# A change to a kernel

A Trainium2 kernel in raw Bass. Each change is traced through the code before it is run; then its result is given, and at the end why.

## The inputs

From the reference program:

~~~python
kernel_name = 'mk_rec_standalone_d1_rec_r8_a6d737'
_drawn_inputs = setup_inputs
def setup_inputs(seed: int=0):
    np.random.seed(seed)
    _w = jnp.asarray
    def _rec_inputs():
        import jax
        import jax.numpy as jnp
        _rk = jax.random.key(seed)
        r_x = -0.000112629 + 1.00026 * jax.random.normal(jax.random.fold_in(_rk, 1), (1024, 50, 300), jnp.float32)
        r_label_embedding = -1.64977e-06 + 0.999867 * jax.random.normal(jax.random.fold_in(_rk, 2), (1024, 200, 300), jnp.float32)
        return (r_x, r_label_embedding)
    r_x, r_label_embedding = _rec_inputs()
    def _L0_rec_setup():
        import jax, jax.numpy as jnp
        import numpy as np
        E, U, C, T, N, B, K = (300, 300, 4, 8, 50, 512, 200)
        P = E * (E - 1) // 2
        PAD = jnp.float32(-2 ** 32 + 1)
        def _attn_pool(x, mask, w_a, b_a, w_b):
            score = jnp.exp((x @ w_a + b_a) @ w_b)
            score = jnp.where(mask == 0, PAD, score)
            p = jax.nn.softmax(score, axis=1)
            return jnp.einsum('bne,bn->be', x, p[..., 0])
        key = jax.random.key(seed)
        ks = jax.random.split(key, 20)
        s = 0.02
        return {'x': jax.random.normal(ks[0], (B, N, E), jnp.float32), 'label_embedding': jax.random.normal(ks[1], (B, K, U), jnp.float32), 'w1': jax.random.normal(ks[2], (E, T), jnp.float32) * s, 'b1': jnp.zeros((T,), jnp.float32), 'w2': jax.random.normal(ks[3], (T, 1), jnp.float32) * s, 'w3': jax.random.normal(ks[4], (E, T), jnp.float32) * s, 'b3': jnp.zeros((T,), jnp.float32), 'w4': jax.random.normal(ks[5], (T, 1), jnp.float32) * s, 'w5': jax.random.normal(ks[6], (2 * E, E), jnp.float32) * s, 'b5': jnp.zeros((E,), jnp.float32), 'w6': jax.random.normal(ks[7], (E, E), jnp.float32) * s, 'b6': jnp.zeros((E,), jnp.float32), 'w7': jax.random.normal(ks[8], (P, E), jnp.float32) * s, 'b7': jnp.zeros((E,), jnp.float32), 'w8': jax.random.normal(ks[9], (2 * E, U), jnp.float32) * s, 'b8': jnp.zeros((U,), jnp.float32), 'v': jax.random.uniform(ks[10], (E, C), jnp.float32)}
    _L0_rec_all = _L0_rec_setup()
    _L0_rec_in = {k: v for k, v in _L0_rec_all.items() if k in ('w1', 'b1', 'w2', 'w3', 'b3', 'w4', 'w5', 'b5', 'w6', 'b6', 'w7', 'b7', 'w8', 'b8', 'v')}
    del _L0_rec_all
    return {'r_x': r_x, 'r_label_embedding': r_label_embedding, 'L0_rec_w1': _L0_rec_in['w1'], 'L0_rec_b1': _L0_rec_in['b1'], 'L0_rec_w2': _L0_rec_in['w2'], 'L0_rec_w3': _L0_rec_in['w3'], 'L0_rec_b3': _L0_rec_in['b3'], 'L0_rec_w4': _L0_rec_in['w4'], 'L0_rec_w5': _L0_rec_in['w5'], 'L0_rec_b5': _L0_rec_in['b5'], 'L0_rec_w6': _L0_rec_in['w6'], 'L0_rec_b6': _L0_rec_in['b6'], 'L0_rec_w7': _L0_rec_in['w7'], 'L0_rec_b7': _L0_rec_in['b7'], 'L0_rec_w8': _L0_rec_in['w8'], 'L0_rec_b8': _L0_rec_in['b8'], 'L0_rec_v': _L0_rec_in['v']}
def setup_inputs(seed=0):
    import zlib
    import numpy as np
    out = dict(_drawn_inputs(seed))
    spreads = {'L0_rec_b1': (0.0, 0.8),
     'L0_rec_b3': (0.0, 0.8),
     'L0_rec_b5': (0.0, 0.1),
     'L0_rec_b6': (0.0, 0.1),
     'L0_rec_b7': (0.0, 0.1),
     'L0_rec_b8': (0.0, 0.1)}
    factors = {'L0_rec_w1': 8.0, 'L0_rec_w2': 8.0, 'L0_rec_w3': 8.0, 'L0_rec_w4': 8.0}
    for name, (base, spread) in spreads.items():
        noise = np.random.default_rng([zlib.crc32(name.encode()), seed]).standard_normal(out[name].shape)
        drawn = base * np.exp(spread * noise) if base else spread * noise
        out[name] = jnp.asarray(drawn.astype(out[name].dtype))
    for name, factor in factors.items():
        out[name] = (out[name] * factor).astype(out[name].dtype)
    return out
~~~

## The kernel

This version passes the check below. Parts that the changes do not touch are left out, as marked.

~~~python
from contextlib import ExitStack
import concourse.bass as bass
import numpy as np
from concourse import mybir
F32 = mybir.dt.float32
U32 = mybir.dt.uint32
BF16 = mybir.dt.bfloat16
ALU = mybir.AluOpType
ACT = mybir.ActivationFunctionType
AX = mybir.AxisListType
P = 128
E = 300
PAD = float(-2 ** 32 + 1)
REST = E - 2 * P
FOLD = 8
QUAD = 4
# ... lines 17 to 47 left out
def tile_rows():
# ... lines 49 to 54 left out
    for i in range(7):
        q = p % REST
        own.append((2 * P + q, 2 * P + (q + 3 * i + 1 + p // REST) % REST))
    left, right = np.full(P, -1), np.full(P, -1)
    for r in range(4):
        for j in range(7):
            left[7 * r + j] = 2 * P + 40 + r
            right[7 * r + j] = 2 * P + (40 + r + 3 * j + 3) % REST
# ... lines 63 to 65 left out
    for left, buf, j0, n in UNITS:
        kind, k = KINDS[buf]
        for j in range(j0, j0 + n):
            if left == "own":
                tiles.append(own[sum(CUSTOM[:k]) + j])
# ... lines 71 to 75 left out
LAST_ROWS = 50
UNITS, KINDS = unit_table()
BUFS = len(KINDS)
NU = len(UNITS)
SHORT = next(k for k, u in enumerate(UNITS) if KINDS[u[1]] == ("own", 4))
FIRST_USE = [min(k for k, u in enumerate(UNITS) if u[1] == b) for b in range(BUFS)]
LAST_USE = [max(k for k, u in enumerate(UNITS) if u[1] == b) for b in range(BUFS)]
NT = sum(u[3] for u in UNITS)
UNIT_TILE = [sum(u[3] for u in UNITS[:k]) for k in range(NU + 1)]
def rec_kernel(nc, x, label, w13, w24, w5, w6t, w8, bcols, b8, w7p, vleft, vright, out):
    B, N, _ = x.shape
    K = label.shape[1]
    HID = w24.shape[0]
    VC = vleft.shape[1] // NT
    CHUNKS = [(c * P, min(P, E - c * P)) for c in range((E + P - 1) // P)]
    NCH = len(CHUNKS)
    NBT = B // P
    NS = 2 * NBT
    UB = P // FOLD
    M = 2 * UB
    PARTS = P // 2 // UB
    T = N // FOLD
    TT = PARTS * T
    XROWS = 2 * TT
    XSLOTS = 9
    LR = 5
    LC = K // LR
    LSLOTS = 13
    ROUNDS = [1 << k for k in range(FOLD.bit_length() - 1)]
    SSLOTS = 3
    CSLOTS = 4
    WSLOTS = 3
    WUNITS = 2
    NWB = (NU + WUNITS - 1) // WUNITS
    AHEAD = 2
    WCOLS = WUNITS * QUAD * E
    SHIFT = FIRST_USE[KINDS.index(("A", 5))]
    BEGIN = [NU * (b // 2) + SHIFT * (b % 2) for b in range(NBT)]
    END = [p + NU for p in BEGIN]
    POS = END[-1]
    def live(p):
        return [b for b in range(NBT) if BEGIN[b] <= p < END[b]]
    def live_at(n):
        return live(NU * (n // BUFS) + FIRST_USE[n % BUFS])
    def folded(p):
        n = UNITS[p % NU][3]
        return 0 if len(live(p)) == 2 or n == 1 else min(2, n - 1)
    BLOCKS = [(c, k) for c in range(-(-POS // NU)) for k in range(NWB) if c * NU + k * WUNITS < POS]
    FROM = [c * NU + k * WUNITS for c, k in BLOCKS]
    LAST = [min(c * NU + min((k + 1) * WUNITS, NU), POS) - 1 for c, k in BLOCKS]
# ... lines 126 to 156 stand in the diff
    for q in range(START, POS):
        done = 0
        for b in range(NBT - 1):
            steps = range(END[b] + LATER, END[b + 1] + LATER if b < NBT - 2 else POS)
            share = [1 if any(a <= k < z for a, z in DOTS) else 2 for k in steps]
            rows = K if b < NBT - 2 else EARLY_ROWS
            done += rows * sum(w for k, w in zip(steps, share) if k <= q) // sum(share)
        LABELS_BY[q] = done
    TAIL_CHUNKS = (NBT * K - LABELS_BY[POS - 1]) // LR
    STOP = POS + TAIL_CHUNKS
# ... lines 167 to 172 left out
    X_WIDE_DONE, X_DONE = DOTS[WIDE - 1][1] + L_FREE, DOTS[NS - 1][1] + L_FREE
    L_WIDE = next(n for n in range(2 * NARROW, NBT * LC, NARROW) if L_END[n - 1 - NARROW] >= X_DONE - 1)
    L_SLOT = [n % NARROW if n < L_WIDE else (n - L_WIDE + NARROW) % LSLOTS for n in range(NBT * LC)]
# ... lines 176 to 181 left out
    def x_free(s):
        return 0 if s == 1 else DOTS[s][1] + X_FREE
    def labels_by(q):
        return LABELS_BY[min(q, STOP - 1)]
    def released(n):
        return (l_summed if SHARED[n] else l_used), sum(SHARED[k] == SHARED[n] for k in range(n + 1))
    ctx = ExitStack()
    with ctx:
        def sb(name, shape, dt=F32):
            return ctx.enter_context(nc.sbuf_tensor(name, shape, dt))
        def sem(name):
            return ctx.enter_context(nc.semaphore(name))
        def sems(name, n):
            return [sem(f"{name}{k}") for k in range(n)]
        stream = sb("stream", [P, max(XSLOTS * T, LSLOTS * LR) * E])
        xring = stream[:, 0:XSLOTS * T * E].rearrange("p (k t e) -> p k t e", k=XSLOTS, t=T)
        lring = stream[:, 0:LSLOTS * LR * E].rearrange("p (k r e) -> p k r e", k=LSLOTS, r=LR)
        wring = sb("wring", [P, WSLOTS, WCOLS])
        sring = sb("sring", [P, SSLOTS, 2, QUAD, P])
        cring = sb("cring", [P, CSLOTS, 2, QUAD, P])
        NAMES = ("A", "B") + LEFTS
        lefts = sb("lefts", [P, (len(NAMES) * 4 + 2) * P])
        hC = sb("hC", [P, 4, P])
        poolT = sb("poolT", [P, NCH, 2, P])
# ... lines 206 to 209 left out
        wts = sb("wts", [P, TT, 2, UB])
        out8 = sb("out8", [P, 4, E])
        score = sb("score", [P, 2, K])
        w5sb = sb("w5sb", [P, 2 * NCH, E])
        w68 = sb("w68", [P, 2, E])
        w8b = sb("w8b", [P, 2, E])
        wlast = sb("wlast", [P, E])
        ubc = sb("ubc", [P, 2, E + 1])
        onehot = sb("onehot", [P, UB])
        both = sb("both", [P, 2, UB])
        headmask = sb("headmask", [P, 2])
        den = sb("den", [P, 2, 2])
        denjunk = sb("denjunk", [P, 2])
        ident = sb("ident", [P, P])
        b8row = sb("b8row", [1, E])
        lastone = sb("lastone", [1, REST + 1])
        bcol = sb("bcol", [P, 3, NCH])
        gcol = sb("gcol", [P, NT])
        small = sb("small", [P, 3, 2, 3 * TT + 3 * PARTS])
        junk = sb("junk", [P, 2, 2, E], BF16)
        absjunk = sb("absjunk", [P, 2, E], BF16)
        absum = sb("absum", [P, 3, TT])
        masked = sb("masked", [P, 3, TT])
        padv = sb("padv", [P, 1])
        tick = sb("tick", [P, 1])
        cspace = cring[:].rearrange("p s h j l -> p (s h j l)")
        w1T = cspace[0:HID, 0:2 * E + 2].rearrange("p (k e) -> p k e", k=2)
        w2sb = sb("w2sb", [HID, 2])
# ... lines 238 to 245 stand in the diff
                 for b in range(NBT)]
        A0, B0, C0 = 0, A_ROWS, A_ROWS + B_ROWS
# ... lines 248 to 253 stand in the diff
        consts = sem("consts")
# ... lines 255 to 260 stand in the diff
        s_in = sems("s_in", SSLOTS)
        lefta_in = sems("lefta_in", NBT)
        leftb_in = sems("leftb_in", NBT)
        w7_in = sems("w7_in", WSLOTS)
        dots_done = sem("dots_done")
        abs_done = sem("abs_done")
        exp_done = sem("exp_done")
        link = sem("link")
        max_done = sem("max_done")
        prob_raw = sem("prob_raw")
        den_done = sem("den_done")
        wts_done = sem("wts_done")
        x_used = sem("x_used")
        pool_out = sem("pool_out")
# ... lines 275 to 281 stand in the diff
        d_stored = sems("d_stored", NBT)
        c_ready = sem("c_ready")
        c_used = sem("c_used")
        w7_ready = sem("w7_ready")
        f7_out = sem("f7_out")
        out8_ready = sem("out8_ready")
        l_used = sem("l_used")
        l_product = sem("l_product")
        l_summed = sem("l_summed")
        out_stored = sems("out_stored", 2)
        dots = [small[:, k, :, 0:TT] for k in range(3)]
        expo = [small[:, k, :, TT:2 * TT] for k in range(3)]
        prob = [small[:, k, :, 2 * TT:3 * TT] for k in range(3)]
        maxi = [small[:, k, :, 3 * TT:3 * TT + PARTS] for k in range(3)]
        maxo = [small[:, k, :, 3 * TT + PARTS:3 * TT + 2 * PARTS] for k in range(3)]
        part = [small[:, k, :, 3 * TT + 2 * PARTS:3 * TT + 3 * PARTS] for k in range(3)]
        by_part = lambda a: a.rearrange("p h (j t) -> p h j t", t=T)
        x_v = x.rearrange("(s b) (f t) e -> s (b f) t e", b=UB, f=FOLD)
# ... lines 300 to 303 left out
        def left_of(name, b):
            return lefts[:, left_at(name, b):left_at(name, b) + P]
        block = ctx.enter_context(nc.Block())
        @block.sync
        def _(sp):
            def rows_in(dst, src, s):
                full = E // P
                sp.dma_start(dst[:, 0:full, :], src[0:full * P, :].rearrange("(c p) n -> p c n", p=P)).then_inc(s, 16)
                sp.dma_start(dst[0:E - full * P, full, :], src[full * P:E, :]).then_inc(s, 16)
            def x_load(n):
                if X_BEFORE[n] is not None:
                    sp.wait_ge(x_used, X_BEFORE[n] // PARTS + 1)
                sp.dma_start(xring[:, X_SLOT[n]], x_v[n]).then_inc(x_in[X_SLOT[n]], 16)
            def l_load(n):
                if L_BEFORE[n] is not None:
                    sp.wait_ge(*released(L_BEFORE[n]))
                else:
                    sp.wait_ge(x_used, WIDE if n < NARROW else NS)
                sp.dma_start(lring[:, L_SLOT[n]], label_v[n // LC, :, n % LC]).then_inc(l_in[L_SLOT[n]], 16)
            def turned(b, row, pitch, rows, tiles):
                return bass.AP(hrows[b].tensor, row * P, [[P, rows], [pitch * P, tiles], [1, P]])
            def left_load(b):
                if b >= 4:
                    sp.wait_ge(c_ready, END[b - 4])
                sp.wait_ge(a_stored[b], 16 * 2)
                for name in ("A32", "A64"):
                    row = A0 + int(name[1:])
                    sp.dma_start(left_of(name, b), hrows[b][row:row + P]).then_inc(lefta_in[b], 16)
                sp.wait_ge(bc_stored[b], 16 * 4)
                for name in ("B32", "B64", "B96"):
                    row = B0 + int(name[1:])
                    sp.dma_start(left_of(name, b), hrows[b][row:row + P]).then_inc(leftb_in[b], 16)
                four = bass.AP(hrows[b].tensor, C0 * P, [[0, 4], [P, 32], [1, P]])
                sp.dma_start(left_of("C", b), four).then_inc(leftb_in[b], 16)
            def s_load(n):
                kind, own = KINDS[n % BUFS]
                s = s_in[n % SSLOTS]
                for b in live_at(n):
                    tiles = sring[:, n % SSLOTS, b % 2]
                    sp.wait_ge(a_stored[b], 16 * 2)
                    if kind != "A":
                        sp.wait_ge(bc_stored[b], 16 * 4)
                    if kind == "D":
                        sp.wait_ge(d_stored[b], 16 * 2)
                    if kind in ("A", "B", "D"):
                        row = {"A": A0, "B": B0, "D": D0}[kind] + QUAD * own
                        src = bass.AP(hrows[b].tensor, row * P, [[P, P], [1, QUAD * P]])
                        sp.dma_start(tiles.rearrange("p j l -> p (j l)"), src).then_inc(s, 16)
                        continue
                    for side in range(2):
                        j0, ni = 2 * side, CUSTOM[own]
                        if own == 4:
                            for r in range(4):
                                row = C0 + 40 + r + (0 if side else 3)
                                src = bass.AP(hrows[b].tensor, row * P, [[0 if side else 3 * P, 7], [1, P]])
                                sp.dma_start(tiles[7 * r:7 * r + 7, j0, :], src).then_inc(s, 16)
                            row = C0 + (0 if side else 22)
                            sp.dma_start(tiles[28:LAST_ROWS, j0, :], hrows[b][row:row + 22]).then_inc(s, 16)
                            continue
                        if own == 0:
                            half = 0 if side else 64
                            sp.dma_start(tiles[0:64, j0, :], hrows[b][A0 + half:A0 + half + 64]).then_inc(s, 16)
                            sp.dma_start(tiles[64:P, j0, :], hrows[b][B0 + half:B0 + half + 64]).then_inc(s, 16)
                            j0, ni = j0 + 1, 1
                        i0 = max(0, 2 * own - 1)
                        for k, (r0, r1) in enumerate(((0, REST), (REST, 2 * REST), (2 * REST, P))):
                            src = turned(b, C0, 0, r1 - r0, ni) if side else turned(b, C0 + 3 * i0 + 1 + k, 3, r1 - r0, ni)
                            sp.dma_start(tiles[r0:r1, j0:j0 + ni, :], src).then_inc(s, 16)
            sp.dma_start(w1T, w13.rearrange("h (k e) -> h k e", k=2)).then_inc(setup_in, 16)
            sp.dma_start(w2sb[:], w24).then_inc(setup_in, 16)
            for n in range(XSLOTS):
                x_load(n)
            rows_in(w5sb[:, 0:NCH], w5[0:E, :], w_in)
            rows_in(w5sb[:, NCH:2 * NCH], w5[E:2 * E, :], w_in)
# ... lines 378 to 384 stand in the diff
            for q in range(START, STOP):
                if q == 0:
                    s_load(0)
                    left_load(0)
                    s_load(1)
                for n in [n for n in range(XSLOTS, NS * PARTS) if x_free(X_BEFORE[n] // PARTS) == q]:
                    x_load(n)
                if q == 0:
                    for n in range(2, SSLOTS):
                        s_load(n)
                if 0 <= q < POS:
                    for n in BUFFERS:
                        if NU * (n // BUFS) + LAST_USE[n % BUFS] == q and n + SSLOTS in BUFFERS:
                            sp.wait_ge(c_ready, q + 1)
# ... lines 399 to 401 left out
                            left_load(b)
                for n in [n for n in range(NBT * LC) if L_LOAD[n] == q]:
                    l_load(n)
        @block.gpsimd
        def _(pool):
            ki = [0]
            def step(ins):
                ki[0] += 1
                ins.then_inc(consts, 1)
                pool.wait_ge(consts, ki[0])
# ... lines 412 to 417 stand in the diff
                dst = bass.AP(hrows[b].tensor, row * P, [[P, n], [n * P, times], [1, P]])
                pool.dma_start(dst, src.unsqueeze(1).to_broadcast([n, times, P])).then_inc(s, 16)
                row += n * times
                pool.dma_start(hrows[b][row:row + rest], src[0:rest]).then_inc(s, 16)
            def rows_out(b):
                pool.wait_ge(h_ready, b + 1)
                hB = left_of("B", b)
                pool.dma_start(hrows[b][B0:B0 + P], hB).then_inc(bc_stored[b], 16)
                pool.dma_start(hrows[b][B0 + P:B0 + B_ROWS], hB[0:B_ROWS - P]).then_inc(bc_stored[b], 16)
                again(b, C0, hC[0:REST, b % 4, :], bc_stored[b])
                again(b, D0, hC[32:REST, b % 4, :], d_stored[b])
# ... lines 429 to 441 left out
        def _(pe):
            ops = [0]
            def side_bank():
                ops[0] += 1
                if ops[0] > 2:
                    pe.wait_ge(side_ev, ops[0] - 2)
                return side[(ops[0] - 1) % 2]
            def turn(src):
                dst = side_bank()
                for c, (o, n) in enumerate(CHUNKS):
                    mm = pe.transpose(dst[0:n, c * P:(c + 1) * P], src[:, o:o + n], ident[:])
                mm.then_inc(side_mm, 1)
            def pool_rows(s):
# ... lines 455 to 460 stand in the diff
                        pe.matmul(dst[j * M:(j + 1) * M, 0:E], wts[:, j * T + t].rearrange("p h b -> p (h b)"),
                                  xring[:, X_SLOT[s * PARTS + j], t, :], start=(t == 0), stop=(t == T - 1))
                for j in range(PARTS):
                    mm = pe.matmul(dst[j * M:(j + 1) * M, E:E + 2], both[:].rearrange("p h b -> p (h b)"),
                                   part[s % 3][:, :, j], start=True, stop=True)
                mm.then_inc(x_used, 1)
            def mix(b):
                pe.wait_ge(side_ev, ops[0])
                dst = side_bank()
                for q in range(2 * NCH):
                    nk = CHUNKS[q % NCH][1]
                    mm = pe.matmul(dst[:, 0:E], poolT[0:nk, q % NCH, q // NCH, :], w5sb[0:nk, q, :],
                                   start=(q == 0), stop=(q == 2 * NCH - 1))
# ... lines 474 to 480 stand in the diff
                        n += 1
                        pe.matmul(dst[0:n, 0:E], lastone[:], b8row[:], start=True, stop=False)
                    for c, (_, nk) in enumerate(CHUNKS):
                        mm = pe.matmul(dst[0:n, 0:E], w6T[0:nk, c, o:o + n], w8a[0:nk, c, :],
                                       start=(c == 0 and n <= P and o + n <= E), stop=(c == NCH - 1))
                    mm.then_inc(side_mm, 1)
            def unit(p):
                _, _, j0, n = UNITS[p % NU]
                n_block = BLOCK_OF[p]
                for b in live(p):
# ... lines 491 to 494 left out
                if folded(p):
                    pe.wait_ge(w7_in[n_block % WSLOTS], 16 * (n_block // WSLOTS + 1))
                first = UNIT_TILE[FROM[n_block] % NU]
                for j in range(n):
                    t = UNIT_TILE[p % NU] + j
                    rows = P if p % NU != SHORT else LAST_ROWS
                    w = wring[0:rows, n_block % WSLOTS, (t - first) * E:(t - first + 1) * E]
                    for b in live(p):
                        mm = pe.matmul(acc[b % 4][:, 0:E], cring[0:rows, p % CSLOTS, b % 2, j0 + j, :], w,
                                       start=(p == BEGIN[b] and j == 0), stop=(p == END[b] - 1 and j == n - 1))
                mm.then_inc(c_used, 1)
            def out8_all(b):
                pe.wait_ge(side_ev, ops[0])
                dst = side_bank()
                pe.matmul(dst[:, 0:E], left_of("A", b), w68[:, 0, :], start=True, stop=False)
                pe.matmul(dst[:, 0:E], left_of("B", b), w68[:, 1, :], start=False, stop=False)
                for c in range(2):
                    pe.matmul(dst[:, 0:E], f7T[:, c, :], w8b[:, c, :], start=False, stop=False)
# ... lines 513 to 532 stand in the diff
                for b in whole(MIX, q):
                    mix(b)
# ... lines 535 to 540 stand in the diff
                for b in ended(OUT8, q):
                    out8_all(b)
        @block.scalar
        def _(act):
            ops = [0]
            def side_bank():
                ops[0] += 1
                act.wait_ge(side_mm, ops[0])
                return side[(ops[0] - 1) % 2]
            def cp(dst, src):
                return nc.scalar.activation(dst, src, ACT.Copy)
            def biased(dst, src, col):
                return nc.scalar.activation(dst, src, ACT.Identity, bias=col)
            def absolute(s, r):
                n, k = s * PARTS + r // T, s * TT + r
                if r % T == 0:
                    act.wait_ge(x_in[X_SLOT[n]], 16 * X_COUNT[n])
                if k >= 2:
# ... lines 559 to 566 stand in the diff
                ins.then_inc(exp_done, 1)
            def softexp(s):
                k = s % 3
                act.wait_ge(max_done, s + 1)
                nc.scalar.activation(prob[k], expo[k], ACT.Exp).then_inc(prob_raw, 1)
            def pools_out(s):
                act.wait_ge(den_done, 2 * (s + 1))
                nc.scalar.activation(flat[:, s % 2, :], pooled[s % 2][:, 0:E], ACT.Copy,
                                     scale=den[:, s % 2, 1:2]).then_inc(pool_out, 1)
            def pools_turned(s):
                src, b = side_bank(), s % 2 * (P // 2)
                for c, (_, n) in enumerate(CHUNKS):
                    ins = cp(poolT[0:n, c, :, b:b + P // 2].rearrange("p h (j u) -> p h j u", u=UB),
                             src[0:n, c * P:(c + 1) * P].rearrange("p (j h u) -> p h j u", h=2, u=UB))
# ... lines 581 to 587 stand in the diff
                act.dma_start(hrows[b][A0:A0 + P], hA).then_inc(a_stored[b], 16)
                act.dma_start(hrows[b][A0 + P:A0 + A_ROWS], hA[0:A_ROWS - P]).then_inc(a_stored[b], 16)
                biased(left_of("B", b), src[:, P:2 * P], bcol[:, 0, 1:2])
                biased(hC[0:REST, b % 4, :], src[0:REST, 2 * P:3 * P], bcol[0:REST, 0, 2:3]).then_inc(side_ev, 1)
# ... lines 592 to 598 stand in the diff
                    cp(dst, src[0:n + 1 if c == 2 else n, 0:E]).then_inc(side_ev, 1)
            def f7_turned(b):
                src = side_bank()
                for c in range(2):
                    biased(f7T[:, c, :], src[:, c * P:(c + 1) * P], bcol[:, 2, c:c + 1])
                biased(hC[64:64 + REST, b % 4, :], src[0:REST, 2 * P:3 * P], bcol[0:REST, 2, 2:3]).then_inc(side_ev, 1)
            def out8_done(b):
                src = side_bank()
                if b >= 4:
                    act.wait_ge(*released((b - 3) * LC - 1))
                cp(out8[:, b % 4, :], src[:, 0:E]).then_inc(side_ev, 1)
                act.wait_ge(side_ev, ops[0])
                act.sem_inc(out8_ready, 1)
            def w7_load(n):
                k = BLOCKS[n][1]
                a, z = UNIT_TILE[k * WUNITS] * E, UNIT_TILE[min((k + 1) * WUNITS, NU)] * E
                if n >= WSLOTS:
                    act.wait_ge(c_used, LAST[n - WSLOTS] + 1)
                act.dma_start(wring[:, n % WSLOTS, 0:z - a], w7p[:, a:z]).then_inc(w7_in[n % WSLOTS], 16)
            def w7_scale(p):
                n, u = BLOCK_OF[p], p % NU
                first = UNIT_TILE[FROM[n] % NU]
                if p == FROM[n]:
                    act.wait_ge(w7_in[n % WSLOTS], 16 * (n // WSLOTS + 1))
                for t in range(UNIT_TILE[u], UNIT_TILE[u + 1] - folded(p)):
                    w = wring[:, n % WSLOTS, (t - first) * E:(t - first + 1) * E]
                    ins = nc.scalar.activation(w, w, ACT.Copy, scale=gcol[:, t:t + 1])
                ins.then_inc(w7_ready, 1)
            def sums(n):
                m, q0 = n // LC, n % LC * LR
                act.wait_ge(l_product, released(n)[1])
                for k in range(LR):
                    row = lring[:, L_SLOT[n], k, :]
                    ins = nc.scalar.activation(row, row, ACT.Copy, accum_out=score[:, m % 2, q0 + k:q0 + k + 1])
                ins.then_inc(l_summed, 1)
            act.dma_start(vl, vleft).then_inc(v_in, 16)
            act.dma_start(vr, vright).then_inc(v_in, 16)
# ... lines 636 to 644 stand in the diff
                if 0 <= q < POS:
                    if q in FROM and FROM.index(q) + 2 < len(BLOCKS):
                        w7_load(FROM.index(q) + 2)
                    if q + AHEAD < POS:
# ... lines 649 to 656 stand in the diff
                if q == -1:
                    for p in range(AHEAD):
                        w7_scale(p)
                for b in ended(F7_OUT, q):
                    act.wait_ge(c_used, END[b])
                    cp(flat7[:], acc[b % 4][:, 0:E]).then_inc(f7_out, 1)
                for s in at(TURN_OUT, q):
                    pools_turned(s)
                for b in whole(MIX_OUT, q):
# ... lines 666 to 671 stand in the diff
                    out8_done(b)
                for n in [n for n in range(FIRST_SHARED, NBT * LC) if SHARED[n] and L_END[n] == q]:
# ... lines 674 to 713 stand in the diff
            def linked(ins, n, j):
                ins.then_inc(link, 1)
                dve.wait_ge(link, n * LINKS + j)
            def carry():
                nc.vector.memset(tick[:], 0.0)
            def maxima(n):
                k = n % 3
                dve.wait_ge(exp_done, n + 1)
                dve.wait_ge(abs_done, (n + 1) * TT)
                linked(nc.vector.tensor_scalar(masked[:, k, :], absum[:, k, :], 0.0, None, ALU.is_equal), n, 1)
                carry()
                for hd in range(2):
                    ins = nc.vector.copy_predicated(expo[k][:, hd, :], masked[:, k, :].bitcast(U32),
                                                    padv[:].to_broadcast([P, TT]))
                linked(ins, n, 2)
                linked(nc.vector.tensor_reduce(maxi[k], by_part(expo[k]), AX.X, ALU.max), n, 3)
# ... lines 730 to 733 left out
                nc.vector.tensor_tensor(by_part(expo[k]), by_part(expo[k]),
                                        maxi[k].unsqueeze(3).to_broadcast([P, 2, PARTS, T]),
                                        ALU.subtract).then_inc(max_done, 1)
            def weights(n):
# ... lines 738 to 741 left out
                nc.vector.tensor_tensor(
                    wts[:], prob[k].rearrange("p h t -> p t h").unsqueeze(3).to_broadcast([P, TT, 2, UB]),
                    onehot[:].unsqueeze(1).unsqueeze(1).to_broadcast([P, TT, 2, UB]), ALU.mult).then_inc(wts_done, 1)
                nc.vector.tensor_reduce(part[k], by_part(prob[k]), AX.X, ALU.add).then_inc(wts_done, 1)
            def denominators(n):
                dve.wait_ge(x_used, n + 1)
                nc.vector.scalar_tensor_tensor(
                    out=denjunk[:], in0=pooled[n % 2][:, E:E + 2], scalar=1.0, in1=headmask[:], op0=ALU.mult,
                    op1=ALU.mult, accum_out=den[:, n % 2, 0:1]).then_inc(den_done, 1)
# ... lines 751 to 755 left out
            def landed(n):
                return sum(loads_of(k) for k in range(n % SSLOTS, n + 1, SSLOTS))
            def products(p):
# ... lines 759 to 761 left out
                rows = P if p % NU != SHORT else LAST_ROWS
# ... lines 763 to 772 left out
                if len(tiles) == 1:
                    b, whole = tiles[0], n - folded(p)
                    cut = lambda ring, k, j, m: ring[0:rows, k, b % 2, j:j + m, :]
                    one = left_of(left, b)[0:rows] if left != "own" else None
                    for j in range(j0 + whole, j0 + n):
                        t = UNIT_TILE[p % NU] + j - j0
                        nc.vector.scalar_tensor_tensor(
                            out=cut(cring, p % CSLOTS, j, 1)[:, 0],
                            in0=one if one is not None else cut(sring, nb % SSLOTS, j + 2, 1)[:, 0],
                            scalar=gcol[0:rows, t:t + 1], in1=cut(sring, nb % SSLOTS, j, 1)[:, 0],
                            op0=ALU.mult, op1=ALU.mult)
                    in0 = (one.unsqueeze(1).to_broadcast([rows, whole, P]) if one is not None
                           else cut(sring, nb % SSLOTS, 2, whole))
                    nc.vector.tensor_tensor(cut(cring, p % CSLOTS, j0, whole), in0, cut(sring, nb % SSLOTS, j0, whole),
                                            ALU.mult).then_inc(c_ready, 1)
                    return
                cut = lambda ring, k, j: ring[0:rows, k, :, j:j + n, :]
                if left == "own":
                    in0 = cut(sring, nb % SSLOTS, 2)
                else:
                    even, odd = (left_at(left, b) for b in sorted(tiles, key=lambda b: b % 2))
                    two = lefts[:, even:even + 2 * (odd - even)].rearrange("p (h l) -> p h l", h=2)[:, :, 0:P]
                    in0 = two.unsqueeze(2).to_broadcast([P, 2, n, P])
                nc.vector.tensor_tensor(cut(cring, p % CSLOTS, j0), in0, cut(sring, nb % SSLOTS, j0),
                                        ALU.mult).then_inc(c_ready, 1)
            def label_row(m, k):
# ... lines 799 to 805 left out
                if SHARED[n]:
                    if r == 0:
                        rows = lring[:, L_SLOT[n]]
                        nc.vector.tensor_tensor(rows, rows, out8[:, m % 4, :].unsqueeze(1).to_broadcast([P, LR, E]),
                                                ALU.mult).then_inc(l_product, 1)
                    return
                row_in = lring[:, L_SLOT[n], r, :]
                ins = nc.vector.scalar_tensor_tensor(
                    out=row_in, in0=row_in, scalar=1.0, in1=out8[:, m % 4, :], op0=ALU.mult, op1=ALU.mult,
                    accum_out=score[:, m % 2, k:k + 1])
                if r == LR - 1:
                    ins.then_inc(l_used, 1)
            for q in range(START, STOP):
# ... lines 819 to 832 stand in the diff
    import concourse.bacc as bacc
    from concourse.bass_utils import run_bass_kernel_spmd
    given = {name: np.asarray(a) for name, a in inputs.items()}
    par = lambda name: given["L0_rec_" + name]
    left, right = tile_rows()
    lo, hi = np.minimum(left, right), np.maximum(left, right)
    full = left >= 0
    pair = np.where(full, lo * (E - 1) - lo * (lo - 1) // 2 + hi - lo - 1, 0)
    assert np.array_equal(np.sort(pair[full]), np.arange(E * (E - 1) // 2))
    def by_row(a, index):
# ... lines 843 to 845 left out
    def cols(b):
        padded = np.zeros((3 * P,), b.dtype)
        padded[:E] = b
        return padded.reshape(3, P).T
    x = given["r_x"]
    rows = -(-x.shape[1] // FOLD) * FOLD
    padded_x = np.zeros((x.shape[0], rows, x.shape[2]), x.dtype)
    padded_x[:, :x.shape[1]] = x
    arrays = {
        "x": padded_x,
        "label": given["r_label_embedding"],
        "w13": np.concatenate([par("w1").T, par("b1")[:, None], par("w3").T, par("b3")[:, None]], 1),
        "w24": np.concatenate([par("w2"), par("w4")], 1),
        "w5": par("w5"),
        "w6t": np.concatenate([par("w6").T, par("b6")[:, None]], 1),
# ... lines 861 to 876 left out
~~~

## The check

Each version is built for the chip and then run in the instruction-level simulator with its race detector on. The run must end, and the outputs must be finite and agree with the reference within bounds. A version can fail by a data race, a semaphore race, a deadlock, NaN or inf, wrong values, a read of memory that it has not written, or a refusal by the build. The simulator fills memory that was never written with NaN and refuses most reads of bytes that still belong to an earlier tile.

## Change 1, to the kernel above

~~~diff
--- before.py
+++ after.py
@@ -126,31 +126,35 @@
     BLOCK_OF = [n for n in range(len(BLOCKS)) for _ in range(FROM[n], LAST[n] + 1)]
     BUFFERS = [n for n in range(BUFS * len(set(c for c, _ in BLOCKS))) if
                NU * (n // BUFS) + LAST_USE[n % BUFS] < POS]
-    DOTS = [(-34, -27), (-27, -20), (-20, -4), (0, 18), (18, 34), (34, 50), (50, 60), (60, 70), (70, 80), (80, 92),
+    DOTS = [(-34, -27), (-27, -20), (-20, 4), (4, 20), (22, 46), (46, 55), (55, 64), (64, 73), (73, 82), (82, 92),
             (105, 119), (128, 142), (151, 165), (174, 188), (197, 211), (220, 234)]
     START = DOTS[0][0]
-    ROWS = [(t // T, t % T, hd) for t in range(TT) for hd in range(2)]
+    HEADED, POOLED = 2, 1
+    ROWS = [[(t // T, t % T, hd) for t in range(TT) for hd in range(2) if s >= HEADED or t // T != POOLED]
+            for s in range(NS)]
+    PAIRS = [sum(len(rows) // 2 for rows in ROWS[:s]) for s in range(NS + 1)]
     WIDE = 10
     X_SLOT = [n % XSLOTS if n < WIDE * PARTS else XSLOTS - PARTS + n % PARTS for n in range(NS * PARTS)]
     X_BEFORE = [max([k for k in range(n) if X_SLOT[k] == X_SLOT[n]], default=None) for n in range(NS * PARTS)]
     X_COUNT = [X_SLOT[:n + 1].count(X_SLOT[n]) for n in range(NS * PARTS)]
     EXP, MAX, SOFT, WEIGH, POOL, DEN, POOL_OUT, TURN, TURN_OUT, MIX, MIX_OUT, HTURN, H_OUT = range(13)
     LATE = (0, 1, 1, 2, 3, 8, 8, 9, 10, 12, 13, 14, 15)
-    HEAD = {0: (0, 2, 3, 3, 3, 6, 7, 7, 8, 0, 0, 0, 0), 1: (0, 1, 1, 2, 2, 6, 6, 6, 7, 7, 7, 7, 7)}
+    HEAD = {0: (0, 1, 1, 2, 2, 5, 5, 5, 5, 0, 0, 0, 0), 1: (0, 0, 0, 1, 1, 5, 5, 5, 5, 5, 8, 8, 9)}
     X_FREE = 7
     L_FREE = 7
     STORED = 7
     F7_OUT, F7_TURN, OUT8 = 1, 2, 4
-    W68 = -23
+    G = DOTS[1][1]
+    W68 = DOTS[1][1] + 11
     def at(event, q):
         return [s for s in range(NS) if DOTS[s][1] - 1 + HEAD.get(s, LATE)[event] == q]
     def whole(event, q):
         return [s // 2 for s in at(event, q) if s % 2 == 1]
     def ended(back, q):
         return [b for b in range(NBT) if END[b] - 1 + back == q]
-    def x_rows(s, q):
+    def by_step(n, s, q):
         a, z = DOTS[s]
-        return XROWS * min(max(q + 1 - a, 0), z - a) // (z - a)
+        return n * min(max(q + 1 - a, 0), z - a) // (z - a)
     LATER = 11
     EARLY_ROWS = 80
     LABELS_BY = {START - 1: 0}
@@ -238,8 +242,10 @@
         w2bc = sb("w2bc", [HID, 2, P])
         scratch = wring[:].rearrange("p s c -> p (s c)")
         vl, vr, vp = (scratch[:, k * NT * VC:(k + 1) * NT * VC] for k in range(3))
-        w8a, w6T = (scratch[:, 3 * NT * VC + k * NCH * E:3 * NT * VC + k * NCH * E + NCH * (E + k)].rearrange(
+        last = (WSLOTS - 1) * WCOLS
+        w8a, w6T = (scratch[:, last + k * NCH * E:last + k * NCH * E + NCH * (E + k)].rearrange(
             "p (c e) -> p c e", c=NCH) for k in range(2))
+        headed = lefts[:, 0:2 * T * E].rearrange("p (h t e) -> p h t e", h=2, t=T)
         A_ROWS, B_ROWS = P + 64, P + 96
         C_ROWS, D_ROWS = P + REST - 1, P + 11
         hrows = [nc.dram_tensor(f"hrows{b}", [A_ROWS + B_ROWS + C_ROWS + D_ROWS, P], F32, kind="Internal").ap()
@@ -248,6 +254,7 @@
         D0 = C0 + C_ROWS
         bank = [ctx.enter_context(nc.psum_tensor(f"bank{k}", [P, 512], F32)) for k in range(8)]
         acc, pooled, side = bank[0:4], bank[4:6], bank[6:8]
+        ups = acc[2:4]
         setup_in = sem("setup_in")
         v_in = sem("v_in")
         w_in = sem("w_in")
@@ -255,6 +262,8 @@
         vconsts = sem("vconsts")
         set_mm = sem("set_mm")
         u_ready = sem("u_ready")
+        head_product = sem("head_product")
+        head_sum = sem("head_sum")
         g_ready = sem("g_ready")
         x_in = sems("x_in", XSLOTS)
         l_in = sems("l_in", LSLOTS)
@@ -275,7 +284,6 @@
         side_mm = sem("side_mm")
         side_ev = sem("side_ev")
         h_ready = sem("h_ready")
-        h_rows = sem("h_rows")
         a_ready = sem("a_ready")
         a_stored = sems("a_stored", NBT)
         bc_stored = sems("bc_stored", NBT)
@@ -378,7 +386,6 @@
             rows_in(w6T, w6t, w_in)
             rows_in(w8a, w8[0:E, :], w_in)
             sp.dma_start(w8b[:], w8[E:E + 2 * P, :].rearrange("(c p) n -> p c n", p=P)).then_inc(w_in, 16)
-            sp.wait_ge(vconsts, 7)
             sp.dma_start(wlast[64:64 + REST, :], w8[E + 2 * P:2 * E, :]).then_inc(w_in, 16)
             sp.dma_start(b8row[:], b8.rearrange("(o e) -> o e", o=1)).then_inc(w_in, 16)
             sp.dma_start(bcol[:].rearrange("p k c -> p (k c)"), bcols).then_inc(w_in, 16)
@@ -412,6 +419,22 @@
             step(nc.gpsimd.memset(ident[:], 0.0))
             step(nc.gpsimd.affine_select(out=ident[:], in_=ident[:], compare_op=ALU.not_equal, fill=1.0,
                                          base=0, pattern=[[-1, P]], channel_multiplier=1))
+            pool.wait_ge(u_ready, 2)
+            for s in range(HEADED):
+                n = s * PARTS + POOLED
+                pool.wait_ge(x_in[X_SLOT[n]], 16 * X_COUNT[n])
+                for hd in range(2):
+                    if s >= 1:
+                        pool.wait_ge(head_sum, 2 * (s - 1) + hd + 1)
+                    nc.gpsimd.tensor_tensor(headed[:, hd], xring[:, X_SLOT[n]],
+                                            ubc[:, hd, 0:E].unsqueeze(1).to_broadcast([P, T, E]),
+                                            ALU.mult).then_inc(head_product, 1)
+            pool.wait_ge(v_in, 32)
+            nc.gpsimd.tensor_tensor(vp, vl, vr, ALU.mult).then_inc(g_ready, 1)
+            step(nc.gpsimd.memset(lastone[:], 1.0))
+            step(nc.gpsimd.memset(lastone[:, 0:REST], 0.0))
+            step(nc.gpsimd.memset(wlast[32:64, :], 0.0))
+            step(nc.gpsimd.memset(hC[32:64], 1.0))
             def again(b, row, src, s):
                 n = src.shape[0]
                 times, rest = (P + n - 1) // n, (P + n - 1) % n
@@ -455,6 +478,7 @@
                 if s >= 2:
                     pe.wait_ge(pool_out, s - 1)
                 pe.wait_ge(wts_done, 2 * (s + 1))
+                pe.wait_ge(vconsts, 5)
                 dst = pooled[s % 2]
                 for t in range(T):
                     for j in range(PARTS):
@@ -474,7 +498,7 @@
                 mm.then_inc(side_mm, 1)
             def fold_w8():
                 pe.wait_ge(w_in, 16 * 12)
-                pe.wait_ge(vconsts, 7)
+                pe.wait_ge(consts, 6)
                 for o, n in CHUNKS:
                     dst = side_bank()
                     if o + n == E:
@@ -513,20 +537,16 @@
                 pe.matmul(dst[:, 0:E], hC[0:64 + REST, b % 4, :], wlast[0:64 + REST, :],
                           start=False, stop=True).then_inc(side_mm, 1)
             pe.wait_ge(setup_in, 32)
-            pe.wait_ge(vconsts, 3)
+            pe.wait_ge(vconsts, 2)
             for hd in range(2):
-                pe.matmul(side[hd][:, 0:E + 1], w2bc[:, hd, :], w1T[:, hd, :],
+                pe.matmul(ups[hd][:, 0:E + 1], w2bc[:, hd, :], w1T[:, hd, :],
                           start=True, stop=True).then_inc(set_mm, 1)
             pe.wait_ge(consts, 2)
-            pe.wait_ge(u_ready, 2)
-            pe.wait_ge(vconsts, 6)
             for q in range(START, STOP):
                 if 0 <= q < POS:
                     unit(q)
                 for s in at(POOL, q):
                     pool_rows(s)
-                if q == W68:
-                    fold_w8()
                 for s in at(TURN, q):
                     pe.wait_ge(pool_out, s + 1)
                     turn(flat[:, s % 2, :])
@@ -535,6 +555,8 @@
                 for b in whole(HTURN, q):
                     pe.wait_ge(side_ev, ops[0])
                     turn(hflat[:])
+                if q == W68:
+                    fold_w8()
                 for b in ended(F7_TURN, q):
                     pe.wait_ge(f7_out, b + 1)
                     turn(flat7[:])
@@ -559,8 +581,17 @@
                     act.wait_ge(abs_done, k - 1)
                 nc.scalar.activation(absjunk[:, k % 2, :], xring[:, X_SLOT[n], r % T, :], ACT.Abs,
                                      accum_out=absum[:, s % 3, r:r + 1]).then_inc(abs_done, 1)
+            def head_sums(s):
+                for hd in range(2):
+                    act.wait_ge(head_product, 2 * s + hd + 1)
+                    for t in range(T):
+                        row, k = headed[:, hd, t], POOLED * T + t
+                        ins = nc.scalar.activation(row, row, ACT.Copy, accum_out=dots[s % 3][:, hd, k:k + 1])
+                    ins.then_inc(head_sum, 1)
             def exps(s):
-                act.wait_ge(dots_done, TT * (s + 1))
+                act.wait_ge(dots_done, PAIRS[s + 1])
+                if s < HEADED:
+                    act.wait_ge(head_sum, 2 * (s + 1))
                 for hd in range(2):
                     ins = nc.scalar.activation(expo[s % 3][:, hd, :], dots[s % 3][:, hd, :], ACT.Exp,
                                                bias=ubc[:, hd, E:E + 1])
@@ -581,7 +612,7 @@
                 ins.then_inc(side_ev, 1)
             def features_out(b):
                 src = side_bank()
-                act.wait_ge(h_rows, 1)
+                act.wait_ge(consts, 6)
                 hA = left_of("A", b)
                 biased(hA, src[:, 0:P], bcol[:, 0, 0:1]).then_inc(a_ready, 1)
                 act.wait_ge(a_ready, b + 1)
@@ -592,7 +623,7 @@
                 act.wait_ge(side_ev, ops[0])
                 act.sem_inc(h_ready, 1)
             def folded_out():
-                act.wait_ge(vconsts, 7)
+                act.wait_ge(consts, 6)
                 for c, (_, n) in enumerate(CHUNKS):
                     src = side_bank()
                     dst = wlast[0:n + 1, :] if c == 2 else w68[:, c, :]
@@ -636,9 +667,11 @@
             act.wait_ge(u_ready, 2)
             for q in range(START, STOP):
                 for s in range(NS):
-                    for r in range((x_rows(s, q - 1) + 1) // 2, (x_rows(s, q) + 1) // 2):
+                    for r in range(by_step(TT, s, q - 1), by_step(TT, s, q)):
                         absolute(s, r)
                 for s in at(EXP, q):
+                    if s < HEADED:
+                        head_sums(s)
                     exps(s)
                 for s in at(SOFT, q):
                     softexp(s)
@@ -649,8 +682,7 @@
                         w7_scale(q + AHEAD)
                 for s in at(POOL_OUT, q):
                     pools_out(s)
-                if q == W68:
-                    folded_out()
+                if q == G:
                     act.wait_ge(g_ready, 2)
                     for n in range(2):
                         w7_load(n)
@@ -666,6 +698,8 @@
                     cp(hflat[:], side_bank()[:, 0:E]).then_inc(side_ev, 1)
                 for b in whole(H_OUT, q):
                     features_out(b)
+                if q == W68:
+                    folded_out()
                 for b in ended(F7_TURN, q - 1):
                     f7_turned(b)
                 for b in ended(OUT8, q - 1):
@@ -674,40 +708,36 @@
                     sums(n)
         @block.vector
         def _(dve):
-            nc.vector.memset(lastone[:], 1.0).then_inc(vconsts, 1)
             nc.vector.memset(padv[:], PAD).then_inc(vconsts, 1)
             dve.wait_ge(setup_in, 32)
             nc.vector.tensor_copy(w2bc[:], w2sb[:].unsqueeze(2).to_broadcast([HID, 2, P])).then_inc(vconsts, 1)
             for hd in range(2):
                 dve.wait_ge(set_mm, hd + 1)
-                nc.vector.tensor_copy(ubc[:, hd, :], side[hd][:, 0:E + 1]).then_inc(u_ready, 1)
-            dve.wait_ge(v_in, 32)
-            nc.vector.tensor_tensor(vp, vl, vr, ALU.mult).then_inc(g_ready, 1)
-            dve.wait_ge(g_ready, 1)
-            nc.vector.tensor_reduce(gcol[:], vp.rearrange("p (t c) -> p t c", c=VC), AX.X, ALU.add).then_inc(g_ready, 1)
+                nc.vector.tensor_copy(ubc[:, hd, :], ups[hd][:, 0:E + 1]).then_inc(u_ready, 1)
             dve.wait_ge(u_ready, 2)
-            dve.wait_ge(consts, 2)
-            nc.vector.tensor_reduce(onehot[:], ident[:].rearrange("p (u f) -> p u f", f=FOLD), AX.X,
-                                    ALU.add).then_inc(vconsts, 1)
-            nc.vector.tensor_reduce(headmask[:], ident[:].rearrange("p (j h u) -> p h j u", h=2, u=UB), AX.XY,
-                                    ALU.add).then_inc(vconsts, 1)
-            dve.wait_ge(vconsts, 5)
-            nc.vector.tensor_copy(both[:], onehot[:].unsqueeze(1).to_broadcast([P, 2, UB])).then_inc(vconsts, 1)
-            nc.vector.memset(lastone[:, 0:REST], 0.0)
-            nc.vector.memset(wlast[32:64, :], 0.0).then_inc(vconsts, 1)
-            nc.vector.memset(hC[32:64], 1.0).then_inc(h_rows, 1)
-            dve.wait_ge(vconsts, 7)
-            dve.wait_ge(g_ready, 2)
+            def masks():
+                dve.wait_ge(consts, 2)
+                nc.vector.tensor_reduce(onehot[:], ident[:].rearrange("p (u f) -> p u f", f=FOLD), AX.X,
+                                        ALU.add).then_inc(vconsts, 1)
+                nc.vector.tensor_reduce(headmask[:], ident[:].rearrange("p (j h u) -> p h j u", h=2, u=UB), AX.XY,
+                                        ALU.add).then_inc(vconsts, 1)
+                dve.wait_ge(vconsts, 4)
+                nc.vector.tensor_copy(both[:], onehot[:].unsqueeze(1).to_broadcast([P, 2, UB])).then_inc(vconsts, 1)
+            def g_sums():
+                dve.wait_ge(g_ready, 1)
+                nc.vector.tensor_reduce(gcol[:], vp.rearrange("p (t c) -> p t c", c=VC), AX.X,
+                                        ALU.add).then_inc(g_ready, 1)
+                dve.wait_ge(g_ready, 2)
             def score_row(s, r):
-                c, t, hd = ROWS[r]
-                n, k = s * PARTS + c, s * TT + r // 2
+                c, t, hd = ROWS[s][r]
+                n, k = s * PARTS + c, PAIRS[s] + r // 2
                 if t == 0 and hd == 0:
                     dve.wait_ge(x_in[X_SLOT[n]], 16 * X_COUNT[n])
                 if r % 2 == 0 and k >= 2:
                     dve.wait_ge(dots_done, k - 1)
                 ins = nc.vector.scalar_tensor_tensor(
                     out=junk[:, k % 2, r % 2, :], in0=xring[:, X_SLOT[n], t, :], scalar=1.0,
-                    in1=ubc[:, hd, 0:E], op0=ALU.mult, op1=ALU.mult, accum_out=dots[s % 3][:, hd, c * T + t:c * T + t + 1])
+                    in1=(ups[hd] if s < HEADED else ubc[:, hd])[:, 0:E], op0=ALU.mult, op1=ALU.mult, accum_out=dots[s % 3][:, hd, c * T + t:c * T + t + 1])
                 if r % 2 == 1:
                     ins.then_inc(dots_done, 1)
             LINKS = 3 + 2 * len(ROUNDS)
@@ -819,14 +849,18 @@
                 if 0 <= q < POS:
                     products(q)
                 for s in range(NS):
-                    for r in range(x_rows(s, q - 1), x_rows(s, q)):
+                    for r in range(by_step(len(ROWS[s]), s, q - 1), by_step(len(ROWS[s]), s, q)):
                         score_row(s, r)
+                if q == DOTS[0][1] - 1:
+                    masks()
                 for k in range(labels_by(q - 1), labels_by(q)):
                     label_row(k // K, k % K)
                 for s in at(MAX, q):
                     maxima(s)
                 for s in at(WEIGH, q):
                     weights(s)
+                if q == G:
+                    g_sums()
                 for s in at(DEN, q):
                     denominators(s)
 def kernel(**inputs):
~~~

### Trace

1. The diff, in order.
- `DOTS`: new step windows. `ROWS` becomes a list per s, new `PAIRS`, `HEADED, POOLED = 2, 1`. `HEAD` has new offsets, `G = DOTS[1][1]` is new, `W68` moves from -23 to `DOTS[1][1] + 11`, `x_rows` becomes `by_step`.
- `w8a, w6T` move inside `wring` to column `last`. `headed` is a view over `lefts`.
- `ups = acc[2:4]` holds the setup product. Semaphores `head_product` and `head_sum` are added, `h_rows` is removed.
- sync: the wait on `vconsts` before the `wlast` load is removed.
- gpsimd: products into `headed`, then `vp`, then memsets of `lastone`, `wlast`, `hC`, counted on `consts`.
- tensor: the `vconsts` and `u_ready` waits change, and `fold_w8` moves below HTURN at a later step.
- scalar: `head_sums` is added, `exps` waits change, `folded_out` moves below H_OUT, and the first `w7_load` calls move to `q == G`.
- vector: setup is split into `masks()` and `g_sums()`, and `score_row` reads `ups` for s < 2.

2. Sizes. UB = 16, PARTS = 4, T = 56 // 8 = 7, TT = 28, NS = 16. WCOLS = 2 * 4 * 300 = 2400, so `last` = 4800. `w8a` takes 900 columns and `w6T` 903, ending at 6603 of 7200. The 44850 pairs make 350 full tiles and one of 50 rows, so NT = 351. With VC = 4, the column count of v, `vl, vr, vp` end at 4212, below 4800. No overlap. `headed` takes 2 * 7 * 300 = 4200 columns of `lefts`. With the six names that `left_load` uses, plus A and B, `lefts` has (8 * 4 + 2) * 128 = 4352; the `LEFTS` line itself is left out. It fits on that reading.

3. Does `w7_load` overwrite live setup data? Blocks 0 and 1 go to columns 0..4799 after `act.wait_ge(g_ready, 2)`, met only after gpsimd wrote `vp` and vector reduced it. Block 2 goes to slot 2 at q = 0, after `folded_out` at q = -9, which waits in `side_bank()` for the PE products reading `w8a` and `w6T`. Closed.

4. Is `headed` ordered? For s = 0, gpsimd waits `u_ready` 2 and `x_in` for n = 1, then raises `head_product` to 2. Scalar at EXP(0), q = -28, sums and raises `head_sum`. For s = 1, `pool.wait_ge(head_sum, 2 * (s - 1) + hd + 1)` gives 1, then 2, so each half is rewritten only after its sums. Later, `features_out(0)` writes A and B in the same bytes at q = -12; scalar passed `act.wait_ge(head_sum, 2 * (s + 1))` = 4 at q = -21. Closed by that wait.

5. Can x slot 1 or 5 be reloaded under the gpsimd read? The reload waits `x_used`, raised by `pool_rows(s)` after `wts_done`, which comes after `max_done`, `exp_done` and `head_sum`. Ordered.

6. `dots_done`: `ROWS[0]` and `ROWS[1]` have 42 rows, so PAIRS runs 0, 21, 42, 70. `exps(0)` waits 21, `exps(1)` 42. Junk halves alternate by k, and `dots_done >= k - 1` covers the writer two pairs back. The skipped part 1 is filled by scalar into other columns. Consistent.

7. `ups` are banks 2 and 3. Vector reads them for s = 0 and 1, up to q = -21, as the one PSUM input of `scalar_tensor_tensor`; the Trainium skill's PSUM page allows at most one PSUM tensor input per VectorE instruction. The next writer is `acc[2]` for b = 2 at q = NU, and PE passed `wts_done` 4 by then, which follows `dots_done` 42. No bank conflict.

8. Constants. `vconsts` counts padv 1, w2bc 2, onehot 3, headmask 4, both 5; PE waits 2, then 5 in `pool_rows`. `consts` counts 2 for `ident` and 6 at `hC`; `fold_w8`, `features_out` and `folded_out` wait 6. The sync wait removed before the load of `wlast[64:108]` guarded disjoint partitions from `wlast[32:64]`. All close.

9. Side bank order. TURN(0) is at -28 + 5 = -23; TURN(1) and MIX(0) at -21 + 5 = -16; HTURN(0) at -13; `fold_w8` at -9. Scalar takes them at -23, -16, -13, -12, -9, in the same order. Afterwards every scalar step lags PE by one. No deadlock here; `g_sums` at -20 depends on gpsimd work that needs only `head_sum` from q = -28.

10. Moving `fold_w8` moved its waits too. It begins with `pe.wait_ge(w_in, 16 * 12)`, twelve DMAs: w5 four, w6T two, w8a two, and `w8b`, `wlast`, `b8row`, `bcol`. In the old order it ran at -23. The old MIX(0), with HEAD[1][9] = 7, ran at -21 + 7 = -14, so the wait came first. In the new order MIX(0) is at -16 and `fold_w8` at -9. Who now orders `w5sb` before `mix(0)`?

11. `mix` reads, in full: `pe.wait_ge(side_ev, ops[0])`, `dst = side_bank()`, then the six products `pe.matmul(dst[:, 0:E], poolT[0:nk, ...], w5sb[0:nk, q, :], ...)`. No `w_in` wait stands there. Earlier on PE are `setup_in` 32, `vconsts` 2, `consts` 2, then `pool_rows` (`pool_out`, `wts_done`, `vconsts` 5) and `turn` (`pool_out`, `side_ev`). The left-out lines of `unit` run only from q = 0.

12. Can the order arrive through another engine? `side_ev` comes from scalar, `wts_done` from vector; neither waits on `w_in` in the printed code they pass before q = -16. The x loads share the sync queue, but `mix(0)` needs only the first nine, issued ahead of `w5sb`. The Trainium skill's DMA page says completion is not FIFO per issuing engine and that the full semaphore count is what shows data landed. So the four DMA writes of `w5sb` and the six PE reads have nothing between them.

13. On scalar, `features_out(0)` at q = -12 reads `bcol[:, 0, 0:1]`, loaded under `w_in`. Formerly `folded_out` came first and its wait on `side_mm` carried PE's `w_in` wait across. Now `folded_out` is at -9, and ahead of that read `features_out` itself waits only `side_mm` and `consts` 6.

14. Would the read meet bytes not yet written instead? The w5 DMAs follow nine 1 MiB loads on the queue, and `mix(0)` comes after the scoring of s = 0 and s = 1, whose last part is the eighth of those loads. The bytes have probably landed by then, so values would likely be right in a run; the missing order remains on every schedule and is what the race detector reports.

15. Weighing: buffer moves, head products, bank reuse and side order hold. The fault is the unordered `w5sb` read in `mix(0)`. A read of bytes not yet written is possible only if the load is very late. The forecast is a data race in SBUF between the weight DMA and the first mix.

Verdict before the run: it fails with a data race (chance of passing: 4 in 100).

### Result

The version failed with a data race.

~~~text
RaceCondition: Single-core race (core 0)
READ(w5sb) without proper synchronization with prior op WRITE(w5sb) that updates w_in to 16, but this READ only waited on w_in >= 0. The prior op is SDMA packets on HWDGE queue of SP (qSPDynamicHW) engines 0,1,2,3,4,5,6,7,8,9,10,11,12,13,14,15 (#11 on engine 0).
Prior Instruction I-63 :  SP DMACopy out=[dt.float32@w5sb_set:[[1800, 128], [300, 2], [1, 300]]] in=[dt.float32@in_w5_set:[[300, 128], [38400, 2], [1, 300]]] queue=qSPDynamicHW mode=Copy oob_is_err=True cce_op=AluOpType.bypass single_packet=False ant_dge_precooked=True  update:S[w_in]+=16
Current Instruction I-1983 :  PE Matmult wait:S[side_ev]>=1 out=[dt.float32@bank6_set:[[512, 128], [1, 300]]] in=[dt.float32@w5sb_set:[[1800, 128], [1, 300]], dt.float32@poolT_set:[[768, 128], [1, 128]]] start_tensor_calc=True stop_tensor_calc=False tile_size=(128, 128) tile_position=(0, 0) 
~~~

## Trying a fix

Steps 10 to 12 found this: I-63 is the SP load of `w5sb`, which brings `w_in` to 16, and I-1983 is a PE product of `mix` that waited on no `w_in` count. A wait in `mix` also covers step 13's `bcol` read through `side_mm`.

~~~diff
--- before.py
+++ after.py
@@ -490,4 +490,5 @@
                 mm.then_inc(x_used, 1)
             def mix(b):
+                pe.wait_ge(w_in, 16 * 12)
                 pe.wait_ge(side_ev, ops[0])
                 dst = side_bank()
~~~

All twelve loads raise `w_in` to 192, and none of them waits on PE, so the wait can neither deadlock nor pass early. `features_out(0)` follows `side_mm` from HTURN, which PE raises after `mix(0)`, so `bcol` is ordered as well. `fold_w8` keeps its own wait. What remains is a fault in the moved setup that the race hid, in `headed`, `ups` or a left-out line; the recount found none. Chance of passing: 87 in 100.

The patched version passed the check.

The pass confirms that the wait in `mix`, with the chain through `side_mm`, leaves no race that the check reports; the patched version was not run on a chip. It cures the fault and keeps the whole change. `mix(0)` now also awaits the loads it does not read, since all twelve share `w_in`; the wait left in `fold_w8` is redundant. One wait before PE's step loop would serve too.

## Why change 1 failed

The deciding rule, from the Trainium skill's DMA page, is that only the full semaphore count shows the data landed. Before the change, `fold_w8` with its `pe.wait_ge(w_in, 16 * 12)` ran at `W68 = -23`, ahead of `mix(0)` at -20 - 1 + 7 = -14, and so covered it. A chip has no other order here and could multiply stale bytes; whether the load would be late enough was not run.

The trace in hindsight. The forecast was right. Steps 10 to 12 decided it: the steps -9 and -16, the twelve DMAs behind `w_in`, and the absence of any carried wait.

Two remarks are inexact, both harmlessly. Step 9 says the gpsimd work "needs only `head_sum`", but it also waits `u_ready` 2, `x_in` and `v_in` 32. Step 11 lists `pool_out` in `pool_rows` and `side_ev` in `turn` among the earlier waits on PE, but neither of those two runs before `mix(0)`: the first needs s >= 2, and the second needs a third `side_bank()` use, which is `mix(0)` itself.

Step 13's read of `bcol` in `features_out(0)` was not reported by the message. Step 14's "probably landed" is a guess that no run tested. Step 2 rested on the left-out `LEFTS`. The patched version passes with the head products, `ups` and the `wring` reuse unchanged, which settles those doubts for the checker only.

To carry over. When a block that holds the only wait on a load semaphore is moved later on its engine, list every reader that relied on that wait, on the same engine or through a semaphore chain, and check which are no longer ordered after it.
